# Re-timing of the feed-forward matmuls and the next chunk's Mamba preparation in the 64-slot schedule, with a new order of users for the two shared PSUM ring banks

A Trainium2 kernel in raw Bass, reviewed for correctness before it was run.

## The reference

~~~python
import numpy as np
import jax
import jax.numpy as jnp
def _softmax(x, axis=-1):
    return jax.nn.softmax(x, axis=axis)
def _gelu(x):
    return jax.nn.gelu(x, approximate=True)
def _silu(x):
    return jax.nn.silu(x)
def _sigmoid(x):
    return jax.nn.sigmoid(x)
def _layernorm(x, axis=-1, eps=1e-05):
    m = jnp.mean(x, axis=axis, keepdims=True)
    v = jnp.var(x, axis=axis, keepdims=True)
    return (x - m) / jnp.sqrt(v + eps)
def _scatter_add(tgt, idx, src, axis=0):
    return tgt.at[idx].add(src)
def _segment_sum(src, seg, n):
    return jax.ops.segment_sum(src, seg, n)
kernel_name = 'mk_sandwich_d1_jaxref_r4_68d77b'
def setup_inputs(seed: int=0):
    np.random.seed(seed)
    _w = jnp.asarray
    def _L0_attn_setup():
        import jax, jax.numpy as jnp
        import numpy as np
        B, L, D_MODEL = (2, 256, 256)
        EXPAND = 2
        D_INNER = EXPAND * D_MODEL
        D_STATE = 16
        D_CONV = 4
        DT_RANK = D_MODEL // 16
        def _mamba(x, W_in, conv_w, conv_b, W_xproj, W_dt, b_dt, A_log, D_skip, W_out):
            b, l, _ = x.shape
            xz = jnp.einsum('bld,de->ble', x, W_in)
            x_in, z = jnp.split(xz, 2, axis=-1)
            xt = jnp.transpose(x_in, (0, 2, 1))
            xt = jnp.pad(xt, ((0, 0), (0, 0), (D_CONV - 1, 0)))
            conv = jax.lax.conv_general_dilated(xt, conv_w, window_strides=(1,), padding='VALID', dimension_numbers=('NCH', 'OIH', 'NCH'), feature_group_count=D_INNER)
            conv = conv + conv_b[None, :, None]
            u = jax.nn.silu(jnp.transpose(conv, (0, 2, 1)))
            x_dbl = jnp.einsum('bld,de->ble', u, W_xproj)
            dt_lr = x_dbl[..., :DT_RANK]
            Bm = x_dbl[..., DT_RANK:DT_RANK + D_STATE]
            Cm = x_dbl[..., DT_RANK + D_STATE:]
            delta = jax.nn.softplus(jnp.einsum('blr,rd->bld', dt_lr, W_dt) + b_dt)
            A = -jnp.exp(A_log)
            dA = jnp.exp(jnp.einsum('bld,dn->bldn', delta, A))
            dBu = (delta * u)[..., None] * Bm[:, :, None, :]
            def step(h, inp):
                dA_t, dBu_t, C_t = inp
                h = dA_t * h + dBu_t
                y_t = jnp.einsum('bdn,bn->bd', h, C_t)
                return (h, y_t)
            h0 = jnp.zeros((b, D_INNER, D_STATE), x.dtype)
            _, ys = jax.lax.scan(step, h0, (jnp.swapaxes(dA, 0, 1), jnp.swapaxes(dBu, 0, 1), jnp.swapaxes(Cm, 0, 1)))
            y = jnp.swapaxes(ys, 0, 1)
            y = y + D_skip * u
            y = y * jax.nn.silu(z)
            out = jnp.einsum('bld,de->ble', y, W_out)
            return out
        key = jax.random.key(seed)
        ks = jax.random.split(key, 8)
        s = 0.02
        x = jax.random.normal(ks[0], (B, L, D_MODEL), jnp.float32)
        W_in = jax.random.normal(ks[1], (D_MODEL, 2 * D_INNER), jnp.float32) * s
        conv_w = jax.random.normal(ks[2], (D_INNER, 1, D_CONV), jnp.float32) * 0.2
        conv_b = jnp.zeros((D_INNER,), jnp.float32)
        W_xproj = jax.random.normal(ks[3], (D_INNER, DT_RANK + 2 * D_STATE), jnp.float32) * s
        W_dt = jax.random.normal(ks[4], (DT_RANK, D_INNER), jnp.float32) * DT_RANK ** (-0.5)
        b_dt = jnp.full((D_INNER,), -4.6, jnp.float32)
        A_log = jnp.log(jnp.broadcast_to(jnp.arange(1, D_STATE + 1, dtype=jnp.float32), (D_INNER, D_STATE)))
        D_skip = jnp.ones((D_INNER,), jnp.float32)
        W_out = jax.random.normal(ks[5], (D_INNER, D_MODEL), jnp.float32) * s
        return dict(x=x, W_in=W_in, conv_w=conv_w, conv_b=conv_b, W_xproj=W_xproj, W_dt=W_dt, b_dt=b_dt, A_log=A_log, D_skip=D_skip, W_out=W_out)
    _L0_attn_in = _L0_attn_setup()
    def _L0_ffn_setup():
        import jax, jax.numpy as jnp
        import numpy as np
        TOP_K = 2
        NUM_EXPERTS = 8
        key = jax.random.key(seed)
        ks = jax.random.split(key, 8)
        h, d, ds, E = (256, 128, 256, NUM_EXPERTS)
        s = 1.0 / np.sqrt(h)
        return {'x': jax.random.normal(ks[0], (2, 512, h), jnp.float32), 'router': jax.random.normal(ks[1], (h, E), jnp.float32) * s, 'experts_gate': jax.random.normal(ks[2], (E, h, d), jnp.float32) * s, 'experts_up': jax.random.normal(ks[3], (E, h, d), jnp.float32) * s, 'experts_down': jax.random.normal(ks[4], (E, d, h), jnp.float32) * (1.0 / np.sqrt(d)), 'shared_gate': jax.random.normal(ks[5], (h, ds), jnp.float32) * s, 'shared_up': jax.random.normal(ks[6], (h, ds), jnp.float32) * s, 'shared_down': jax.random.normal(ks[7], (ds, h), jnp.float32) * (1.0 / np.sqrt(ds))}
    _L0_ffn_in = _L0_ffn_setup()
    _d = {'L0_attn_x': _L0_attn_in['x'], 'L0_attn_W_in': _L0_attn_in['W_in'], 'L0_attn_conv_w': _L0_attn_in['conv_w'], 'L0_attn_conv_b': _L0_attn_in['conv_b'], 'L0_attn_W_xproj': _L0_attn_in['W_xproj'], 'L0_attn_W_dt': _L0_attn_in['W_dt'], 'L0_attn_b_dt': _L0_attn_in['b_dt'], 'L0_attn_A_log': _L0_attn_in['A_log'], 'L0_attn_D_skip': _L0_attn_in['D_skip'], 'L0_attn_W_out': _L0_attn_in['W_out'], 'L0_ffn_router': _L0_ffn_in['router'], 'L0_ffn_experts_gate': _L0_ffn_in['experts_gate'], 'L0_ffn_experts_up': _L0_ffn_in['experts_up'], 'L0_ffn_experts_down': _L0_ffn_in['experts_down'], 'L0_ffn_shared_gate': _L0_ffn_in['shared_gate'], 'L0_ffn_shared_up': _L0_ffn_in['shared_up'], 'L0_ffn_shared_down': _L0_ffn_in['shared_down']}
    _x0 = _d['L0_attn_x']
    _d['L0_attn_x'] = jax.random.normal(jax.random.fold_in(jax.random.key(seed), 1), (2, 4096, 256), dtype=_x0.dtype)
    del _x0
    return _d
def reference(L0_attn_x, L0_attn_W_in, L0_attn_conv_w, L0_attn_conv_b, L0_attn_W_xproj, L0_attn_W_dt, L0_attn_b_dt, L0_attn_A_log, L0_attn_D_skip, L0_attn_W_out, L0_ffn_router, L0_ffn_experts_gate, L0_ffn_experts_up, L0_ffn_experts_down, L0_ffn_shared_gate, L0_ffn_shared_up, L0_ffn_shared_down):
    def _L0_attn_ref(x, W_in, conv_w, conv_b, W_xproj, W_dt, b_dt, A_log, D_skip, W_out):
        import jax, jax.numpy as jnp
        import numpy as np
        B, L, D_MODEL = (2, 256, 256)
        EXPAND = 2
        D_INNER = EXPAND * D_MODEL
        D_STATE = 16
        D_CONV = 4
        DT_RANK = D_MODEL // 16
        def _mamba(x, W_in, conv_w, conv_b, W_xproj, W_dt, b_dt, A_log, D_skip, W_out):
            b, l, _ = x.shape
            xz = jnp.einsum('bld,de->ble', x, W_in)
            x_in, z = jnp.split(xz, 2, axis=-1)
            xt = jnp.transpose(x_in, (0, 2, 1))
            xt = jnp.pad(xt, ((0, 0), (0, 0), (D_CONV - 1, 0)))
            conv = jax.lax.conv_general_dilated(xt, conv_w, window_strides=(1,), padding='VALID', dimension_numbers=('NCH', 'OIH', 'NCH'), feature_group_count=D_INNER)
            conv = conv + conv_b[None, :, None]
            u = jax.nn.silu(jnp.transpose(conv, (0, 2, 1)))
            x_dbl = jnp.einsum('bld,de->ble', u, W_xproj)
            dt_lr = x_dbl[..., :DT_RANK]
            Bm = x_dbl[..., DT_RANK:DT_RANK + D_STATE]
            Cm = x_dbl[..., DT_RANK + D_STATE:]
            delta = jax.nn.softplus(jnp.einsum('blr,rd->bld', dt_lr, W_dt) + b_dt)
            A = -jnp.exp(A_log)
            dA = jnp.exp(jnp.einsum('bld,dn->bldn', delta, A))
            dBu = (delta * u)[..., None] * Bm[:, :, None, :]
            def step(h, inp):
                dA_t, dBu_t, C_t = inp
                h = dA_t * h + dBu_t
                y_t = jnp.einsum('bdn,bn->bd', h, C_t)
                return (h, y_t)
            h0 = jnp.zeros((b, D_INNER, D_STATE), x.dtype)
            _, ys = jax.lax.scan(step, h0, (jnp.swapaxes(dA, 0, 1), jnp.swapaxes(dBu, 0, 1), jnp.swapaxes(Cm, 0, 1)))
            y = jnp.swapaxes(ys, 0, 1)
            y = y + D_skip * u
            y = y * jax.nn.silu(z)
            out = jnp.einsum('bld,de->ble', y, W_out)
            return out
        return _mamba(x, W_in, conv_w, conv_b, W_xproj, W_dt, b_dt, A_log, D_skip, W_out)
    def _L0_ffn_ref(x, router, experts_gate, experts_up, experts_down, shared_gate, shared_up, shared_down):
        import jax, jax.numpy as jnp
        import numpy as np
        TOP_K = 2
        NUM_EXPERTS = 8
        b, s, h = x.shape
        E = router.shape[1]
        shared_act = jax.nn.silu(jnp.einsum('bsh,hd->bsd', x, shared_gate))
        shared_up_out = jnp.einsum('bsh,hd->bsd', x, shared_up)
        shared_out = jnp.einsum('bsd,dh->bsh', shared_act * shared_up_out, shared_down)
        router_probs = jax.nn.softmax(jnp.einsum('bsh,he->bse', x, router), axis=-1)
        topk_probs, topk_idx = jax.lax.top_k(router_probs, TOP_K)
        coef = jnp.sum(jax.nn.one_hot(topk_idx, E, dtype=x.dtype) * topk_probs[..., None], axis=2)
        coef = coef.reshape(b * s, E)
        x_flat = x.reshape(b * s, h)
        gate = jnp.einsum('th,ehd->etd', x_flat, experts_gate)
        up = jnp.einsum('th,ehd->etd', x_flat, experts_up)
        expert_out = jnp.einsum('etd,edh->eth', jax.nn.silu(gate) * up, experts_down)
        routed = jnp.einsum('eth,te->th', expert_out, coef)
        return routed.reshape(b, s, h) + shared_out
    x = L0_attn_x
    x = x + _layernorm(_L0_attn_ref(_layernorm(x, axis=-1), L0_attn_W_in, L0_attn_conv_w, L0_attn_conv_b, L0_attn_W_xproj, L0_attn_W_dt, L0_attn_b_dt, L0_attn_A_log, L0_attn_D_skip, L0_attn_W_out), axis=-1)
    x = x + _layernorm(_L0_ffn_ref(_layernorm(x, axis=-1), L0_ffn_router, L0_ffn_experts_gate, L0_ffn_experts_up, L0_ffn_experts_down, L0_ffn_shared_gate, L0_ffn_shared_up, L0_ffn_shared_down), axis=-1)
    return x
_drawn_inputs = setup_inputs
def setup_inputs(seed=0):
    import zlib
    import numpy as np
    out = dict(_drawn_inputs(seed))
    spreads = {'L0_attn_conv_b': (0.0, 0.1),
     'L0_attn_b_dt': (-4.599999904632568, 0.6),
     'L0_attn_D_skip': (1.0, 0.2)}
    factors = {'L0_attn_W_xproj': 8.0, 'L0_attn_W_dt': 8.0, 'L0_attn_A_log': 8.0}
    for name, (base, spread) in spreads.items():
        noise = np.random.default_rng([zlib.crc32(name.encode()), seed]).standard_normal(out[name].shape)
        drawn = base * np.exp(spread * noise) if base else spread * noise
        out[name] = jnp.asarray(drawn.astype(out[name].dtype))
    for name, factor in factors.items():
        out[name] = (out[name] * factor).astype(out[name].dtype)
    return out
~~~

## The kernel before

This version passed the check below.

Parts that the change does not touch are left out, as marked.

~~~python
from contextlib import ExitStack
import concourse.bass as bass
from concourse import mybir
class Stage:
    def __init__(self, sem, per):
        self.sem, self.per = sem, per
    def at(self, chunk, k=None):
        value = chunk * self.per + (self.per if k is None else k)
        return max(value, 0)
def mamba_moe_kernel(nc, x, w_in, conv_w, conv_b, w_xproj, w_dt, b_dt, a_log, d_skip, w_out,
                     router, e_gate, e_up, e_down, s_gate, s_up, s_down, out):
    f32 = mybir.dt.float32
    ALU, ACT, X = mybir.AluOpType, mybir.ActivationFunctionType, mybir.AxisListType.X
    P = 128
    BATCH, LENGTH, DM = x.shape
    DI, TAPS = conv_w.shape[0], conv_w.shape[2]
    NS = a_log.shape[1]
    RANK = w_dt.shape[0]
    E = router.shape[1]
    T = 512
    NT = T // P
    KM = DM // P
    J = DI // P
    SH = s_gate.shape[1] // P
    F = SH + E
    CHUNKS = BATCH * LENGTH // T
    EPS = 1e-5
    ROW_B, ROW_DT, ROW_C, ROW_K = 0, 32, 64, 96
    XD_ROWS = ROW_C + NS
    HTS = 2
    DAS = 2
    HS = 3
    with ExitStack() as ctx:
        def sb(name, shape, dt=f32):
            return ctx.enter_context(nc.sbuf_tensor(name, shape, dt))
        def ps(name):
            return ctx.enter_context(nc.psum_tensor(name, [P, 512], f32))
        def stage(name, per):
            return Stage(ctx.enter_context(nc.semaphore(name)), per)
        WIN = sb("w_in_sb", [P, KM, 2 * DI])
        WG = sb("w_gate_sb", [P, KM, F, P])
        WU = sb("w_up_sb", [P, KM, F, P])
        WD = sb("w_down_sb", [P, F, DM])
        WO = sb("w_out_sb", [P, J, DM])
        WX = sb("w_xproj_sb", [P, J, XD_ROWS])
        WDT = sb("w_dt_sb", [P, DI])
        WR = sb("router_sb", [P, KM, E])
        CW = sb("conv_w_sb", [P, J, TAPS])
        CB_ = sb("conv_b_sb", [P, J])
        BDT = sb("b_dt_sb", [P, J])
        DSK = sb("d_skip_sb", [P, J])
        ANEG = sb("a_neg", [P, J, NS])
        EPS4, HALF4, ONE = sb("eps", [P, NT]), sb("minus_half", [P, NT]), sb("one", [P, 1])
        MINUS4 = sb("minus_one", [P, NT])
        VE = {w: sb(f"var_eps_{w}", [P, NT]) for w in ("xa", "o", "x1", "y")}
        IDN = sb("ident", [P, P])
        DIAG = sb("diag_d", [P, J, P])
        RANKS = sb("ranks", [P, E])
        XA = sb("xa", [P, NT, DM])
        ZB = sb("z_buf", [P, J, T])
        XN = ZB[:, 0:2, :].rearrange("p j t -> p (j t)").rearrange("p (a d) -> p a d", a=NT)
        XT = ZB[:, 2:4, :]
        YI = sb("y_init", [P, NT, DI])
        HALO = sb("halo", [P, BATCH, J, TAPS - 1])
        HEAD = sb("head", [P, J, TAPS - 1])
        HEAD1, HEAD2 = sb("head1", [P, J, 2]), sb("head2", [P, J, 1])
        U = sb("u", [P, 2, J, T])
        YD = sb("y_d", [P, J, T])
        SZ = sb("silu_z", [P, 2, NT, DI])
        DL = sb("delta", [P, 2, J, T])
        XD = sb("x_dbl", [P, 2, T])
        CT = sb("c_t", [P, 2, NT, NS])
        BB = sb("b_rows", [P, 2, T])
        BU = sb("d_bu", [P, 4, 2, T])
        H = sb("h", [P, HS, J, T])
        CARRY = sb("carry", [P, BATCH, NS, J])
        YT = sb("y_t", [P, NT, DI])
        XR = sb("xr", [P, NT, DM])
        X1T = sb("x1_t", [P, KM, T])
        TG = sb("silu_gate", [P, 2, T])
        HF = sb("hidden", [P, 2, T])
        UP = sb("up", [P, 2, T])
        CB = sb("coef_rows", [P, 2, T])
        ST = {w: sb(f"stats_{w}", [P, NT, 6]) for w in ("xa", "o")}
        ST["x1"] = ST["y"] = ST["o"]
        MV = {w: sb(f"mean_var_{w}", [P, NT, 2]) for w in ("xa", "o", "x1", "y")}
        RS = {w: sb(f"rstd_{w}", [P, NT]) for w in ("xa", "o", "x1", "y")}
        MR = {w: sb(f"mean_rstd_{w}", [P, NT]) for w in ("xa", "o", "x1", "y")}
        R_SMALL = sb("r_small", [P, 4, NT])
        RMAX, RSUM, RINV, R1 = (R_SMALL[:, i, :] for i in range(4))
        RM = sb("r_mask", [P, NT, E])
        COEF = sb("coef", [P, NT, E])
        B_ROWS = nc.dram_tensor("b_rows_hbm", [2, NS, T], f32).ap()
        K_ROWS = nc.dram_tensor("coef_rows_hbm", [2, E, T], f32).ap()
        HT = [ps(f"ht{i}") for i in range(HTS)]
        DN = [ps("dn0"), ps("dn1")]
        RP, RQ, RL = (DN[0][:, 64 + 32 * i:64 + 32 * i + NT * E].rearrange("p (a e) -> p a e", a=NT)
                      for i in range(3))
        DA = [ps(f"d_a{i}") for i in range(DAS)]
        RING = [ps("ring0"), ps("ring1")]
        const_ld, xa_ld = stage("const_ld", 0), stage("xa_ld", 16)
        xr_ld, out_st = stage("xr_ld", 16), stage("out_st", 16)
        bb_ld = [stage(f"bb{i}_ld", 16 * NS // 2) for i in range(2)]
        cb_ld = [stage(f"cb{i}_ld", 16 * E // 2) for i in range(2)]
        b_out, k_out = stage("b_out", 16), stage("k_out", 16)
        zeroed, ident_made, consts = stage("zeroed", 0), stage("ident_made", 0), stage("consts", 0)
        a_exp, ffn_ld = stage("a_exp", 0), stage("ffn_ld", 0)
        ht_full = stage("ht_full", NT * NS)
        full = {w: stage(f"{w}_full", n) for w, n in dict(
            yd=J, xt=KM, xin=J, z=NT, x1t=KM, gt=F, up=F, cf=1, xd=1, ct=1, dl=J, du=NT).items()}
        o_full, rt_full = stage("o_full", NT), stage("rt_full", 1)
        down = stage("down", F)
        ex = stage("ex", NS * J)
        yd, yinit, xt = stage("yd", J), stage("yinit", NT), stage("xt", KM)
        rstd = {w: stage(f"rstd_{w}_s", 2) for w in ("xa", "o", "x1", "y")}
        softplus = stage("softplus", J)
        halo = stage("halo_s", J)
        x1t, tg, up = stage("x1t_s", KM), stage("tg_s", F), stage("up_s", F)
        rex, cff = stage("rex", 1), stage("cff", 1)
        xd, ct = stage("xd_s", 1), stage("ct_s", 1)
        tap0 = stage("tap0", J)
        shift = {w: stage(f"shift_{w}", 1 if w == "o" else 2) for w in ("xa", "o", "x1", "y")}
        stream = {w: stage(f"stream_{w}", NT) for w in ("o", "y")}
        scan, add_c, carry = stage("scan", NS * J), stage("add_c", NS * NT), stage("carry_s", NS)
        stats = {w: stage(f"stats_{w}_s", 2 * NT) for w in ("xa", "o", "x1", "y")}
        norm = {w: stage(f"norm_{w}", NT) for w in ("xa", "x1")}
        resid = {w: stage(f"resid_{w}", NT) for w in ("o", "y")}
        y_gate = stage("y_gate", NT)
        conv, u_s, sz = stage("conv", J * TAPS), stage("u_s", J), stage("sz", NT)
        RT_STEPS = 18
        rt = stage("rt", RT_STEPS)
        bu = stage("bu", 2 * NS)
        hf = stage("hf", SH + 2 * E)
        du = stage("du", J)
        head = stage("head_s", 6)
        def hf_done(k):
            return k + 1 if k < SH else SH + 2 * (k + 1 - SH)
        def up_used(k):
            return k + 1 if k < SH else hf_done(k) - 1
        SLOTS = NS * NT
        XIN_PE, TAP0_ACT = (5, 6, 9, 10), (6, 7, 10, 11)
        TAP = ((7, 7, 8), (8, 9, 9), (11, 11, 11), (12, 12, 13))
        YD_PE, YD_ACT, OUT_PE = (3, 3, 4, 4), (4, 4, 5, 5), 6
        Z_PE = (12, 14, 17, 18)
        SILU = {11: [("u", 0), ("u", 1)], 15: [("u", 2), ("u", 3), ("z", 0), ("z", 1)], 19: [("z", 2), ("z", 3)]}
        X1T_PE, GATE_PE = 18, 19
        XD_PE, CF_PE, CT_PE = 24, 25, 56
        DU_PE, DU_ACT = (26, 32, 33, 34), (27, 33, 34, 35)
        DL_PE, DL_ACT = (40, 41, 48, 49), (42, 42, 50, 50)
        DU_POOL = (44, 45, 52, 53)
        def gate_slot(f):
            return GATE_PE + 8 * (f // 2) + f % 2
        def silu_slot(f):
            return GATE_PE + 8 * (f // 2) + 2
        def up_slot(f):
            return gate_slot(f) + 3
        def hf_slot(f):
            return gate_slot(f) + 5
        def down_slot(f):
            return gate_slot(f) + 7
        MIDDLE = ([("xd", 1, 0, 0), ("cf", -1, 0, 1), ("du", 1, 0, 0)],
                  [("du", 1, 1, 0), ("du", 1, 2, 1), ("du", 1, 3, 0)],
                  [("dl", 1, 0, 0), ("dl", 1, 1, 1)], [("dl", 1, 2, 0), ("dl", 1, 3, 1)], [("ct", 1, 0, 0)])
        RING_USE = [("xt", 1, 0, 0), ("xt", 1, 1, 1)]
        RING_USE += [("yd", -1, j, j % 2) for j in range(J)]
        RING_USE += [("xin", 1, j, j % 2) for j in range(J)] + [("z", 1, a, a % 2) for a in range(NT)]
        for pair in range(F // 2):
            RING_USE += [(what, -1, 2 * pair + i, i) for what in ("gt", "up") for i in range(2)] + MIDDLE[pair]
        ring_free = {"yd": (yd, 1), "xt": (xt, 1), "xin": (conv, TAPS), "z": (sz, 1),
                     "gt": (tg, 1), "up": (up, 1), "cf": (cff, 1), "xd": (xd, 1), "ct": (ct, 1),
                     "dl": (softplus, 1), "du": (yinit, 1)}
        def ring_place(what, k):
            return next(i for i, use in enumerate(RING_USE) if use[0] == what and use[2] == k)
        def ring_bank(what, k):
            return RING[RING_USE[ring_place(what, k)][3]]
        def ring_user_before(s, lo, what, k):
            at = ring_place(what, k)
            back, bank = 0, RING_USE[at][3]
            while lo - back >= -2:
                at -= 1
                if at < 0:
                    at, back = len(RING_USE) - 1, back + 1
                before, part, kb, bank_before = RING_USE[at]
                if bank_before == bank and 0 <= lo - back + part < CHUNKS:
                    freed, per = ring_free[before]
                    return freed.sem, freed.at(s - back + part, per * (kb + 1))
            return xt.sem, 0
        def run(body):
            for s in range(-2, CHUNKS + 2):
                body(s, s, s % 2)
        def parts(lo):
            return exists(lo), exists(lo - 1), exists(lo + 1)
        def exists(chunk):
            return 0 <= chunk < CHUNKS
        def tokens(dram, batch, index):
            return dram[batch, bass.ds(index * T, T), :].rearrange("(a p) d -> p a d", p=P)
        block = ctx.enter_context(nc.Block())
        @block.sync
        def _(sp):
            loads = [
                (WIN[:, :, :], w_in.rearrange("(k p) c -> p k c", p=P)),
                (CW[:, :, :], conv_w.rearrange("(j p) o k -> p j (o k)", p=P)),
                (CB_[:, :], conv_b.rearrange("(j p) -> p j", p=P)),
                (BDT[:, :], b_dt.rearrange("(j p) -> p j", p=P)),
                (DSK[:, :], d_skip.rearrange("(j p) -> p j", p=P)),
                (ANEG[:, :, :], a_log.rearrange("(j p) n -> p j n", p=P)),
                (WDT[ROW_DT:ROW_DT + RANK, :], w_dt),
            ]
            ffn_loads = [
                (WO[:, :, :], w_out.rearrange("(j p) c -> p j c", p=P)),
                (WR[:, :, :], router.rearrange("(k p) e -> p k e", p=P)),
            ]
            for k in range(KM):
                rows = slice(k * P, (k + 1) * P)
                for dst, shared, experts in ((WG, s_gate, e_gate), (WU, s_up, e_up)):
                    ffn_loads.append((dst[:, k, 0:SH, :], shared[rows, :].rearrange("p (g f) -> p g f", g=SH)))
                    ffn_loads.append((dst[:, k, SH:F, :], experts[:, rows, :].rearrange("e p f -> p e f")))
            ffn_loads.append((WD[:, 0:SH, :], s_down.rearrange("(g p) c -> p g c", p=P)))
            ffn_loads.append((WD[:, SH:F, :], e_down.rearrange("e p c -> p e c")))
            sp.dma_start(XA[:, :, :], tokens(x, 0, 0)).then_inc(xa_ld.sem, 16)
            with nc.allow_non_contiguous_dma(reason="512 values each"):
                for dst, src in loads:
                    sp.dma_start(dst, src).then_inc(const_ld.sem, 16)
            sp.wait_ge(zeroed.sem, 1)
            wx = w_xproj.rearrange("(j p) c -> p j c", p=P)
            for row, col in ((ROW_B, RANK), (ROW_DT, 0), (ROW_C, RANK + NS)):
                width = RANK if row == ROW_DT else NS
                sp.dma_start(WX[:, :, row:row + width], wx[:, :, col:col + width])\
# ... lines 229 to 232 left out
            def b_store(c, r):
                sp.wait_ge(xd.sem, xd.at(c))
                sp.dma_start(B_ROWS[r, :, :], XD[ROW_B:ROW_B + NS, r, :]).then_inc(b_out.sem, 16)
            def b_row(c, r, n):
# ... lines 237 to 253 left out
            def over_partitions(row):
                return row.unsqueeze(1).to_broadcast([1, P, T])
            def body(s, lo, r, half):
                with_scan, ffn, prep = parts(lo)
                for t in range(SLOTS):
# ... lines 259 to 272 left out
                    if ffn and t == 4:
                        again, stored = tokens(x, 1 - r, half + r - 1), out_st.at(s - 2)
                        sp.wait_ge(out_st.sem, stored)
                        sp.dma_start(XR[:, :, :], again)\
                          .then_inc(xr_ld.sem, 16)
                    if ffn and t in (CF_PE + 2, CF_PE + 3):
                        coef_row(s - 1, 1 - r, t - CF_PE - 2)
                    for e in range(2, E):
                        if ffn and t == hf_slot(SH + e - 2) + 1:
                            coef_row(s - 1, 1 - r, e)
                    if prep and t == XD_PE + 2:
                        b_store(s + 1, 1 - r)
            for s in range(-2, CHUNKS + 2):
                body(s, s, s % 2, s // 2)
            sp.wait_ge(out_st.sem, out_st.at(CHUNKS - 1))
        IDENT_MADE = 2 + E
        CONST_LOADS, FFN_LOADS = (7 + 3) * 16, (2 + 4 * KM + 2) * 16
        @block.tensor
        def _(pe):
# ... lines 292 to 340 left out
            def skip_u(s, lo, a):
                pe.wait_ge(*ring_user_before(s, lo, "du", a))
                for j in range(J):
                    last = nc.tensor.matmul(ring_bank("du", a)[:, j * P:(j + 1) * P],
                                            U[:, (s + 1) % 2, j, a * P:(a + 1) * P], DIAG[:, j, :],
                                            start=True, stop=True)
                last.then_inc(full["du"].sem, 1)
            def transpose_state(c, q):
                n, a = q // NT, q % NT
# ... lines 350 to 374 left out
            def ffn_part(s, lo, t):
# ... lines 376 to 385 left out
                if t == X1T_PE:
                    pe.wait_ge(norm["x1"].sem, norm["x1"].at(c))
                    for k in range(KM):
# ... lines 389 to 391 left out
                        last.then_inc(full["x1t"].sem, 1)
                if t == GATE_PE:
                    pe.wait_ge(x1t.sem, x1t.at(c))
                    pe.wait_ge(resid["o"].sem, resid["o"].at(c))
# ... lines 396 to 401 left out
                for f in range(F):
                    if t == gate_slot(f):
                        pe.wait_ge(*ring_user_before(s, lo, "gt", f))
                        bank = ring_bank("gt", f)
                        for k in range(KM):
                            last = nc.tensor.matmul(bank[:, :], WG[:, k, f, :], X1T[:, k, :],
                                                    start=(k == 0), stop=(k == KM - 1))
                        last.then_inc(full["gt"].sem, 1)
                    if t == up_slot(f):
                        pe.wait_ge(*ring_user_before(s, lo, "up", f))
                        bank = ring_bank("up", f)
                        for k in range(KM):
                            last = nc.tensor.matmul(bank[:, :], WU[:, k, f, :], X1T[:, k, :],
                                                    start=(k == 0), stop=(k == KM - 1))
                        last.then_inc(full["up"].sem, 1)
                    if t == down_slot(f):
                        down_part(c, f)
                if t == CF_PE:
                    pe.wait_ge(rt.sem, rt.at(c))
                    pe.wait_ge(*ring_user_before(s, lo, "cf", 0))
                    bank = ring_bank("cf", 0)
                    for a in range(NT):
                        last = nc.tensor.matmul(bank[0:E, a * P:(a + 1) * P], COEF[:, a, :],
                                                IDN[:, :], start=True, stop=True)
                    last.then_inc(full["cf"].sem, 1)
            def down_part(c, f):
                pe.wait_ge(hf.sem, hf.at(c, hf_done(f)))
# ... lines 429 to 436 left out
            def prep_part(s, lo, o, t):
# ... lines 438 to 443 left out
                for a in range(NT):
                    if t == Z_PE[a]:
# ... lines 446 to 450 left out
                        last.then_inc(full["z"].sem, 1)
                if t == XD_PE:
                    pe.wait_ge(*ring_user_before(s, lo, "xd", 0))
                    for j in range(J):
                        pe.wait_ge(u_s.sem, u_s.at(c, j + 1))
                        last = nc.tensor.matmul(ring_bank("xd", 0)[0:XD_ROWS, :], WX[:, j, :], U[:, o, j, :],
                                                start=(j == 0), stop=(j == J - 1))
                    last.then_inc(full["xd"].sem, 1)
                for j in range(J):
                    if t == DL_PE[j]:
                        if j == 0:
                            pe.wait_ge(xd.sem, xd.at(c))
                        pe.wait_ge(*ring_user_before(s, lo, "dl", j))
                        nc.tensor.matmul(ring_bank("dl", j)[:, :],
                                         WDT[ROW_DT:ROW_DT + RANK, j * P:(j + 1) * P],
                                         XD[ROW_DT:ROW_DT + RANK, o, :], start=True, stop=True)\
                          .then_inc(full["dl"].sem, 1)
                for a in range(NT):
                    if t == DU_PE[a]:
                        skip_u(s, lo, a)
                if t == CT_PE:
                    pe.wait_ge(*ring_user_before(s, lo, "ct", 0))
                    for a in range(NT):
                        last = nc.tensor.matmul(ring_bank("ct", 0)[:, a * NS:(a + 1) * NS],
                                                XD[ROW_C:ROW_C + NS, o, a * P:(a + 1) * P],
                                                IDN[ROW_C:ROW_C + NS, ROW_C:ROW_C + NS],
                                                start=True, stop=True)
                    last.then_inc(full["ct"].sem, 1)
            run(body)
        @block.scalar
        def _(act):
# ... lines 482 to 531 left out
            def ffn_part(s, lo, o, t):
# ... lines 533 to 543 left out
                if t == X1T_PE + 1:
                    for k in range(KM):
                        act.wait_ge(full["x1t"].sem, full["x1t"].at(c, k + 1))
                        act.wait_ge(full["up"].sem, full["up"].at(c - 1))
                        nc.scalar.activation(X1T[:, k, :], DN[k][:, :], ACT.Copy)\
                          .then_inc(x1t.sem, 1)
                if t == GATE_PE + 2:
                    act.wait_ge(rt.sem, rt.at(c, 2))
                    nc.scalar.activation(RP[:, :, :], RP[:, :, :], ACT.Exp).then_inc(rex.sem, 1)
                for f in range(F):
                    if t == silu_slot(f):
                        act.wait_ge(full["gt"].sem, full["gt"].at(c, f + 1))
                        act.wait_ge(hf.sem, hf.at(c, up_used(f - 2)) if f >= 2 else hf.at(c - 1, up_used(F + f - 2)))
                        nc.scalar.activation(TG[:, f % 2, :], ring_bank("gt", f)[:, :], ACT.Silu)\
                          .then_inc(tg.sem, 1)
                    if t == up_slot(f) + 1:
                        act.wait_ge(full["up"].sem, full["up"].at(c, f + 1))
                        nc.scalar.activation(UP[:, f % 2, :], ring_bank("up", f)[:, :], ACT.Copy)\
                          .then_inc(up.sem, 1)
                if t == CF_PE + 1:
                    act.wait_ge(full["cf"].sem, full["cf"].at(c))
                    nc.scalar.activation(XD[ROW_K:ROW_K + E, o, :], ring_bank("cf", 0)[0:E, :],
                                         ACT.Copy).then_inc(cff.sem, 1)
            def prep_part(s, lo, o, t):
# ... lines 568 to 573 left out
                for j in range(J):
                    if t == TAP0_ACT[j]:
# ... lines 576 to 580 left out
                        nc.scalar.activation(U[:, o, j, TAPS - 1:], ring_bank("xin", j)[:, TAPS - 1:], ACT.Identity,
                                             bias=CB_[:, j:j + 1], scale=CW[:, j, TAPS - 1:])\
                          .then_inc(tap0.sem, 1)
                for what, k in SILU.get(t, ()):
                    if what == "u":
                        act.wait_ge(conv.sem, conv.at(c, TAPS * (k + 1)))
                        nc.scalar.activation(U[:, o, k, :], U[:, o, k, :], ACT.Silu).then_inc(u_s.sem, 1)
                    else:
                        act.wait_ge(full["z"].sem, full["z"].at(c, k + 1))
                        act.wait_ge(full["yd"].sem, full["yd"].at(s - 1))
                        nc.scalar.activation(SZ[:, o, k, :], ring_bank("z", k)[:, :], ACT.Silu).then_inc(sz.sem, 1)
                if t == XD_PE + 1:
                    act.wait_ge(full["xd"].sem, full["xd"].at(c))
                    act.wait_ge(b_out.sem, b_out.at(c - 2))
                    nc.scalar.activation(XD[0:XD_ROWS, o, :], ring_bank("xd", 0)[0:XD_ROWS, :], ACT.Copy)\
                      .then_inc(xd.sem, 1)
                for j in range(J):
                    if t == DL_ACT[j]:
                        act.wait_ge(full["dl"].sem, full["dl"].at(c, j + 1))
                        act.wait_ge(du.sem, du.at(c - 2))
                        nc.scalar.activation(DL[:, o, j, :], ring_bank("dl", j)[:, :], ACT.Softplus,
                                             bias=BDT[:, j:j + 1]).then_inc(softplus.sem, 1)
                for a in range(NT):
                    if t == DU_ACT[a]:
                        act.wait_ge(full["du"].sem, full["du"].at(c, a + 1))
                        act.wait_ge(add_c.sem, add_c.at(c - 1, a + 1))
                        nc.scalar.activation(YI[:, a, :], ring_bank("du", a)[:, :], ACT.Copy)\
                          .then_inc(yinit.sem, 1)
                if t == CT_PE + 1:
                    act.wait_ge(full["ct"].sem, full["ct"].at(c))
                    act.wait_ge(add_c.sem, add_c.at(c - 2))
                    nc.scalar.activation(CT[:, o, :, :].rearrange("p a n -> p (a n)"),
                                         ring_bank("ct", 0)[:, 0:NT * NS], ACT.Copy).then_inc(ct.sem, 1)
            run(body)
        @block.vector
        def _(dve):
# ... lines 617 to 642 left out
            def add_state(c, r, q):
                n, a = q // NT, q % NT
                dve.wait_ge(ht_full.sem, ht_full.at(c, q + 1))
                if n == 0:
                    dve.wait_ge(yinit.sem, yinit.at(c, a + 1))
                    dve.wait_ge(ct.sem, ct.at(c))
                    dve.wait_ge(y_gate.sem, y_gate.at(c - 1, a + 1))
                else:
# ... lines 651 to 675 left out
            def dn(a):
                return DN[a // 2][:, (a % 2) * DM:(a % 2 + 1) * DM]
            def body(s, lo, r):
                with_scan, ffn, prep = parts(lo)
# ... lines 680 to 707 left out
            def over(t):
                return t.unsqueeze(2).to_broadcast([P, NT, E])
            def route(c, i):
                if i == 2:
                    dve.wait_ge(rex.sem, rex.at(c))
                elif i > 0:
                    dve.wait_ge(rt.sem, rt.at(c, i))
                logits = DN[0][:, 0:NT * E].rearrange("p (a e) -> p a e", a=NT)
                if i == 0:
                    dve.wait_ge(rt_full.sem, rt_full.at(c))
                    last = nc.vector.tensor_reduce(RMAX, logits, X, ALU.max)
                elif i == 1:
                    last = nc.vector.tensor_tensor(RP[:, :, :], logits, over(RMAX), ALU.subtract)
                elif i == 2:
                    last = nc.vector.tensor_reduce(RSUM, RP[:, :, :], X, ALU.add)
                elif i == 3:
                    last = nc.vector.reciprocal(RINV, RSUM)
                elif i == 4:
                    last = nc.vector.tensor_tensor(RP[:, :, :], RP[:, :, :], over(RINV), ALU.mult)
                elif i in (5, 11):
                    src = RP if i == 5 else RL
                    last = nc.vector.tensor_reduce(R1, src[:, :, :], X, ALU.max)
                elif i in (6, 12):
                    src = RP if i == 6 else RL
                    last = nc.vector.tensor_tensor(RQ[:, :, :], src[:, :, :], over(R1), ALU.is_equal)
                elif i in (7, 13):
                    last = nc.vector.tensor_tensor(RQ[:, :, :], RQ[:, :, :], RANKS[:, :].unsqueeze(1).to_broadcast([P, NT, E]), ALU.mult)
                elif i in (8, 14):
                    last = nc.vector.tensor_reduce(R1, RQ[:, :, :], X, ALU.max)
                elif i in (9, 15):
                    dst = RM if i == 9 else RQ
                    last = nc.vector.tensor_tensor(dst[:, :, :], RQ[:, :, :], over(R1), ALU.is_equal)
                elif i == 10:
                    last = nc.vector.scalar_tensor_tensor(RL[:, :, :], RM[:, :, :], -4.0, RP[:, :, :],
                                                          ALU.mult, ALU.add)
                elif i == 16:
                    last = nc.vector.tensor_tensor(RM[:, :, :], RM[:, :, :], RQ[:, :, :], ALU.add)
                else:
                    last = nc.vector.tensor_tensor(COEF[:, :, :], RM[:, :, :], RP[:, :, :], ALU.mult)
                last.then_inc(rt.sem, 1)
            def ffn_part(c, t):
                if t in (8, 11):
                    a = 0 if t == 8 else 2
                    dve.wait_ge(o_full.sem, o_full.at(c, a + 2))
                    moments("o", c, a, dn(a))
                    moments("o", c, a + 1, dn(a + 1))
                    if a == 2:
                        moments_end("o", c)
                if t in (13, 14):
                    for a in (2 * t - 26, 2 * t - 25):
                        add_stream_o(c, a)
                if t == 15:
                    for a in range(NT):
                        dve.wait_ge(resid["o"].sem, resid["o"].at(c, a + 1))
                        moments("x1", c, a, XR[:, a, :])
                    moments_end("x1", c)
                if t == GATE_PE + 1:
                    route(c, 0)
                    route(c, 1)
                if t in (GATE_PE + 3, GATE_PE + 4):
                    for i in range(8):
                        route(c, 8 * (t - GATE_PE - 3) + 2 + i)
                if t in (61, 62):
                    dve.wait_ge(down.sem, down.at(c))
                    for a in (2 * t - 122, 2 * t - 121):
                        moments("y", c, a, dn(a))
                    if t == 62:
                        moments_end("y", c)
            def conv_part(c, o, t):
                for j in range(J):
                    for i in range(TAPS - 1):
                        if t != TAP[j][i]:
                            continue
                        bank = ring_bank("xin", j)
                        if i == 0:
                            dve.wait_ge(tap0.sem, tap0.at(c, j + 1))
                            dve.wait_ge(head.sem, head.at(c))
                            nc.vector.scalar_tensor_tensor(U[:, o, j, 0:TAPS - 1], bank[:, 0:TAPS - 1],
                                                           CW[:, j, TAPS - 1:], HEAD[:, j, :],
                                                           ALU.mult, ALU.add).then_inc(conv.sem, 1)
                        k = TAPS - 2 - i
                        back = TAPS - 1 - k
                        dve.wait_ge(conv.sem, conv.at(c, TAPS * j + i + 1))
                        nc.vector.scalar_tensor_tensor(U[:, o, j, back:], bank[:, 0:T - back], CW[:, j, k:k + 1],
                                                       U[:, o, j, back:], ALU.mult, ALU.add)\
                          .then_inc(conv.sem, 1)
            run(body)
        @block.gpsimd
        def _(pool):
            nc.gpsimd.memset(IDN[:, :], 0.0).then_inc(ident_made.sem, 1)
            pool.wait_ge(ident_made.sem, 1)
            nc.gpsimd.affine_select(out=IDN[:, :], in_=IDN[:, :], compare_op=ALU.not_equal, fill=1.0,
                                    base=0, pattern=[[-1, P]], channel_multiplier=1)\
              .then_inc(ident_made.sem, 1)
            for e in range(E):
                nc.gpsimd.memset(RANKS[:, e:e + 1], float(E - e)).then_inc(ident_made.sem, 1)
            pool.wait_ge(zeroed.sem, 1)
            pool.wait_ge(consts.sem, 1)
            def before_chunk(c, o):
                def taps(k, width):
                    return CW[:, :, k:k + 1].to_broadcast([P, J, width])
                pool.wait_ge(halo.sem, halo.at(c - 2))
                pool.wait_ge(conv.sem, conv.at(c - 1))
                nc.gpsimd.tensor_tensor(HEAD[:, :, :], HALO[:, o, :, :], taps(0, 3), ALU.mult).then_inc(head.sem, 1)
                nc.gpsimd.tensor_tensor(HEAD1[:, :, :], HALO[:, o, :, 1:], taps(1, 2), ALU.mult)\
                  .then_inc(head.sem, 1)
                nc.gpsimd.tensor_tensor(HEAD2[:, :, :], HALO[:, o, :, 2:], taps(2, 1), ALU.mult)\
                  .then_inc(head.sem, 1)
                pool.wait_ge(head.sem, head.at(c, 3))
                nc.gpsimd.tensor_tensor(HEAD[:, :, 0:2], HEAD[:, :, 0:2], HEAD1[:, :, :], ALU.add)\
                  .then_inc(head.sem, 1)
                pool.wait_ge(head.sem, head.at(c, 4))
                nc.gpsimd.tensor_tensor(HEAD[:, :, 0:1], HEAD[:, :, 0:1], HEAD2[:, :, :], ALU.add)\
                  .then_inc(head.sem, 1)
                pool.wait_ge(head.sem, head.at(c, 5))
                nc.gpsimd.tensor_tensor(HEAD[:, :, :], HEAD[:, :, :],
                                        CB_[:, :].unsqueeze(2).to_broadcast([P, J, TAPS - 1]), ALU.add)\
                  .then_inc(head.sem, 1)
            def rstd_of(w, c):
                used = (norm if w in norm else resid)[w]
                pool.wait_ge(stats[w].sem, stats[w].at(c))
                pool.wait_ge(used.sem, used.at(c - 1))
                nc.gpsimd.tensor_tensor(VE[w][:, :], MV[w][:, :, 1], EPS4[:, :], ALU.add)\
                  .then_inc(rstd[w].sem, 1)
                pool.wait_ge(rstd[w].sem, rstd[w].at(c, 1))
                nc.gpsimd.tensor_tensor(RS[w][:, :], VE[w][:, :], HALF4[:, :], ALU.pow)\
                  .then_inc(rstd[w].sem, 1)
# ... lines 835 to 843 left out
            def inflow(s, n, h):
                pool.wait_ge(bb_ld[n % 2].sem, bb_ld[n % 2].at(s, 16 * (n // 2 + 1)))
                if n == 0:
                    pool.wait_ge(du.sem, du.at(s, 2 * h + 2))
                if n < 2:
                    pool.wait_ge(scan.sem, scan.at(s - 1, (n + NS - 2) * J + 2 * h + 2))
# ... lines 850 to 854 left out
            def body(s, lo, r):
                with_scan, ffn, prep = parts(lo)
                o = 1 - r
                for t in range(SLOTS):
# ... lines 859 to 873 left out
                    for f in range(F):
                        if ffn and t == hf_slot(f):
                            hidden(s - 1, f)
                    if prep and t == 1:
# ... lines 878 to 884 left out
            def hidden(c, f):
                pool.wait_ge(tg.sem, tg.at(c, f + 1))
                pool.wait_ge(up.sem, up.at(c, f + 1))
                pool.wait_ge(down.sem, down.at(c, f - 1))
                nc.gpsimd.tensor_tensor(HF[:, f % 2, :], TG[:, f % 2, :], UP[:, f % 2, :], ALU.mult).then_inc(hf.sem, 1)
# ... lines 890 to 895 left out
            def prep_part(c, s, o, t):
                for j in range(J):
                    if t == DU_POOL[j]:
                        pool.wait_ge(softplus.sem, softplus.at(c, j + 1))
                        pool.wait_ge(full["xd"].sem, full["xd"].at(c))
                        pool.wait_ge(full["du"].sem, full["du"].at(c))
                        nc.gpsimd.tensor_tensor(U[:, o, j, :], DL[:, o, j, :], U[:, o, j, :], ALU.mult)\
                          .then_inc(du.sem, 1)
                if t in (60, 62):
                    inflow(c, 0, (t - 60) // 2)
            run(body)
_INS = ["L0_attn_x", "L0_attn_W_in", "L0_attn_conv_w", "L0_attn_conv_b", "L0_attn_W_xproj",
# ... lines 908 to 910 left out
def kernel(**inputs):
# ... lines 912 to 917 left out
    for name in _INS:
        a = _np.ascontiguousarray(inputs[name])
        arrays[name + "_in"] = a
        args.append(nc.dram_tensor(name + "_in", a.shape, _mybir.dt.from_np(a.dtype),
                                   kind="ExternalInput").ap())
    shape = inputs["L0_attn_x"].shape
    args.append(nc.dram_tensor("out", shape, _mybir.dt.float32, kind="ExternalOutput").ap())
    mamba_moe_kernel(nc, *args)
    r = _run(nc, [arrays], core_ids=[0])
    return r.results[0]["out"]
~~~

## The change

The change spreads the ten gate/up/down groups evenly, one every four slots, with gate always on ring bank 0 and up on bank 1. The next chunk's x_proj, C transpose, D-skip and delta matmuls go into the gaps between groups. `RING_USE` is rebuilt from a `MIDDLE` dict, so each ring matmul still waits for the release of the previous user of its bank. The C transpose and delta steps move well before the end of the chunk, and the final layernorm moments move one slot later to follow the last down projection.

~~~diff
--- before.py
+++ after.py
@@ -143,30 +143,30 @@
         YD_PE, YD_ACT, OUT_PE = (3, 3, 4, 4), (4, 4, 5, 5), 6
         Z_PE = (12, 14, 17, 18)
         SILU = {11: [("u", 0), ("u", 1)], 15: [("u", 2), ("u", 3), ("z", 0), ("z", 1)], 19: [("z", 2), ("z", 3)]}
         X1T_PE, GATE_PE = 18, 19
-        XD_PE, CF_PE, CT_PE = 24, 25, 56
-        DU_PE, DU_ACT = (26, 32, 33, 34), (27, 33, 34, 35)
-        DL_PE, DL_ACT = (40, 41, 48, 49), (42, 42, 50, 50)
-        DU_POOL = (44, 45, 52, 53)
+        XD_PE, CF_PE, CT_PE = 21, 25, 26
+        DU_PE, DU_ACT = (29, 30, 33, 34), (30, 31, 34, 35)
+        DL_PE, DL_ACT = (37, 37, 41, 41), (38, 38, 42, 42)
+        DU_POOL = (44, 45, 48, 49)
         def gate_slot(f):
-            return GATE_PE + 8 * (f // 2) + f % 2
+            return GATE_PE + 4 * f
         def silu_slot(f):
-            return GATE_PE + 8 * (f // 2) + 2
+            return GATE_PE + 4 * f + 1
         def up_slot(f):
+            return gate_slot(f) + 1
+        def hf_slot(f):
             return gate_slot(f) + 3
-        def hf_slot(f):
+        def down_slot(f):
             return gate_slot(f) + 5
-        def down_slot(f):
-            return gate_slot(f) + 7
-        MIDDLE = ([("xd", 1, 0, 0), ("cf", -1, 0, 1), ("du", 1, 0, 0)],
-                  [("du", 1, 1, 0), ("du", 1, 2, 1), ("du", 1, 3, 0)],
-                  [("dl", 1, 0, 0), ("dl", 1, 1, 1)], [("dl", 1, 2, 0), ("dl", 1, 3, 1)], [("ct", 1, 0, 0)])
+        MIDDLE = {0: [("xd", 1, 0, 0)], 1: [("cf", -1, 0, 0), ("ct", 1, 0, 1)],
+                  2: [("du", 1, 0, 0), ("du", 1, 1, 1)], 3: [("du", 1, 2, 0), ("du", 1, 3, 1)],
+                  4: [("dl", 1, 0, 0), ("dl", 1, 1, 1)], 5: [("dl", 1, 2, 0), ("dl", 1, 3, 1)]}
         RING_USE = [("xt", 1, 0, 0), ("xt", 1, 1, 1)]
         RING_USE += [("yd", -1, j, j % 2) for j in range(J)]
         RING_USE += [("xin", 1, j, j % 2) for j in range(J)] + [("z", 1, a, a % 2) for a in range(NT)]
-        for pair in range(F // 2):
-            RING_USE += [(what, -1, 2 * pair + i, i) for what in ("gt", "up") for i in range(2)] + MIDDLE[pair]
+        for k in range(F):
+            RING_USE += [("gt", -1, k, 0), ("up", -1, k, 1)] + MIDDLE.get(k, [])
         ring_free = {"yd": (yd, 1), "xt": (xt, 1), "xin": (conv, TAPS), "z": (sz, 1),
                      "gt": (tg, 1), "up": (up, 1), "cf": (cff, 1), "xd": (xd, 1), "ct": (ct, 1),
                      "dl": (softplus, 1), "du": (yinit, 1)}
         def ring_place(what, k):
@@ -766,13 +766,13 @@
                     route(c, 1)
                 if t in (GATE_PE + 3, GATE_PE + 4):
                     for i in range(8):
                         route(c, 8 * (t - GATE_PE - 3) + 2 + i)
-                if t in (61, 62):
+                if t in (62, 63):
                     dve.wait_ge(down.sem, down.at(c))
-                    for a in (2 * t - 122, 2 * t - 121):
+                    for a in (2 * t - 124, 2 * t - 123):
                         moments("y", c, a, dn(a))
-                    if t == 62:
+                    if t == 63:
                         moments_end("y", c)
             def conv_part(c, o, t):
                 for j in range(J):
                     for i in range(TAPS - 1):
~~~

## The check

The check is the build for the chip, then a run in the instruction-level simulator with its race detector on. The run must end, and the outputs must be finite and agree with the reference within bounds. The ways it can end:

A. it passes
B. a data race: two accesses to the same memory (SBUF, PSUM or DRAM) that nothing orders, a PSUM bank conflict among them
C. a semaphore race: a wait that different increments can meet, or an increment or clear that is not ordered with a wait and can change what the wait sees
D. deadlock or hang: instructions wait on each other for ever, whether the build finds the cycle, the simulator stops, or the run times out
E. NaN or inf turns up in an output or on the way
F. wrong values: finite, but they differ from the reference by more than the check allows
G. a read of memory that was never written or still holds another tile's data, or an access out of bounds
H. the build refuses the kernel: no space, an operand or instruction that the hardware rules do not allow, or a check of the builder such as low-precision accumulation
I. the chip stops the program with an error

## The review, before the run

**Slots.** Here F = 10. Gate runs at 19+4f, silu and up at 20+4f, the up copy at 21+4f, hidden at 22+4f and down at 24+4f. The last down is at slot 60, and the y moments are at 62 and 63 behind `down.at(c)`. All slots fit within 64.

**Ring order against issue order.** TensorE issues gt0 19, up0 20, xd 21, gt1 23, up1 24, cf 25, ct 26, gt2 27, up2 28, du0 29, du1 30, and so on to dl2/dl3 41. `RING_USE` lists each bank's users in the same order. Each release (`tg`, `up`, `xd`, `cff`, `ct`, `yinit`, `softplus`) is issued by ScalarE at a matching later slot. No bank hazard or cycle was found in the visible lines.

**SBUF double buffers.**
- HF: `down.at(c, f - 1)` covers reuse.
- TG and UP: the silu wait on `up_used(f - 2)` covers both, since the up copy follows it in ScalarE order.
- U in place: Pool waits for `full["xd"]` and `full["du"]` before the multiply.
- YI: waits for `add_c.at(c - 1, a + 1)`.
- CT: waits for `add_c.at(c - 2)`, and those adds finish early in the body.
- DL: ScalarE waits for `du.at(c - 2)`.
- Expert coefficients: cf still waits for `rt.at(c)`, and `coef_row` slots follow `CF_PE` and `hf_slot`.

**XD, written by ScalarE and read by TensorE.** ScalarE writes `XD[0:XD_ROWS, o, :]` at slot 22 and increments `xd`. TensorE reads `XD[ROW_C:ROW_C + NS, o, ...]` for ct. The only explicit TensorE wait on that copy is in the delta step: `if j == 0: pe.wait_ge(xd.sem, xd.at(c))`.

Formerly delta was at slot 40 and ct at 56, so ct inherited that wait. Now ct is at 26 and delta at 37. The ct block has only `pe.wait_ge(*ring_user_before(s, lo, "ct", 0))`, which protects the PSUM bank and not XD.

In a full body, gt1 at slot 23 waits for the release of xd on bank 0, so ct is ordered indirectly. That needs `ffn` to be true.

At s = -1, `parts(-1)` gives with_scan false, ffn false and prep true. No gt1, up1 or cf is issued. For ct, `ring_user_before` skips up1 and up0, because chunk -2 does not exist, and stops at z3. It returns `sz.at(0, 4)` = 4.

ScalarE makes that fourth increment at slot 19, before its XD copy at 22. TensorE therefore runs the xd matmul and then the ct matmuls with nothing ordering them after the copy. The read covers partitions 64–79 of buffer 0, which ScalarE is about to write. Unless hidden code zeroes XD, those bytes are also unwritten, so NaN could follow.

At s = 0, ffn is still false and the same explicit wait is missing.

**DN[0], a second suspect.** RP, RQ and RL live in columns 64–159 of DN[0], and VectorE routes there at slots 20–23. `down_part(c, 0)` writes that bank. It used to run at slot 26, after cf at 25 had made TensorE wait for `rt.at(c)`. It now runs at 24, before that wait.

The visible wait, `hf.at(c, hf_done(f))`, depends on TG and UP and not on the end of routing. Unless omitted lines order the two, down matmuls overlap routing at s = 1. The Trainium skill's "PSUM — Partial Sum Buffer" says that two engines in the same bank and quadrant at once is a collision. This comes later than the XD fault.

**Other checks.** Shapes, dtypes and operand partitions are unchanged. Semaphore increments per chunk are unchanged. The arithmetic is unchanged once ordering holds.

**Least trusted place.** The `if t == CT_PE:` block on TensorE in the warm-up body s = -1. It should wait for `xd.at(c)` itself.

A 4%, B 81%, C 2%, D 3%, E 4%, F 2%, G 3%, H 1%, I 0%

Forecast: B

## The result

The version read memory that it had not written, or went out of bounds.

~~~text
RuntimeError: Attempt to read data for sbuf tensor x_dbl (id: 41) accessed memory that's uninitialized
~~~

## The repair

A later version passed the same check. Against the failing version:

~~~diff
--- before.py
+++ after.py
@@ -463,18 +463,19 @@
                         pe.wait_ge(*ring_user_before(s, lo, "dl", j))
                         nc.tensor.matmul(ring_bank("dl", j)[:, :],
                                          WDT[ROW_DT:ROW_DT + RANK, j * P:(j + 1) * P],
                                          XD[ROW_DT:ROW_DT + RANK, o, :], start=True, stop=True)\
                           .then_inc(full["dl"].sem, 1)
                 for a in range(NT):
                     if t == DU_PE[a]:
                         skip_u(s, lo, a)
                 if t == CT_PE:
+                    pe.wait_ge(xd.sem, xd.at(c))
                     pe.wait_ge(*ring_user_before(s, lo, "ct", 0))
                     for a in range(NT):
                         last = nc.tensor.matmul(ring_bank("ct", 0)[:, a * NS:(a + 1) * NS],
                                                 XD[ROW_C:ROW_C + NS, o, a * P:(a + 1) * P],
                                                 IDN[ROW_C:ROW_C + NS, ROW_C:ROW_C + NS],
                                                 start=True, stop=True)
                     last.then_inc(full["ct"].sem, 1)
             run(body)
         @block.scalar
~~~

## Why

**Fault.** The change moved the C transpose ahead of the only explicit TensorE wait on the x_proj copy. In the old table, `XD_PE, CF_PE, CT_PE = 24, 25, 56` and `DL_PE` began at 40. TensorE therefore passed `if j == 0: pe.wait_ge(xd.sem, xd.at(c))` in the delta step before it reached ct. The new values are `21, 25, 26` for xd, cf and ct, with delta from 37, so ct runs first. The `if t == CT_PE:` block then had one wait of its own, `pe.wait_ge(*ring_user_before(s, lo, "ct", 0))`. That wait protects the PSUM bank, while the block reads `XD[ROW_C:ROW_C + NS, o, a * P:(a + 1) * P]`.

**Order of events at s = -1** (c = 0, only `prep` true):
- ct has index 20 in `RING_USE`, on bank 1. Walking back on that bank, up1 (18) and up0 (15) belong to chunk -2, which does not exist. The walk stops at z3 (13).
- The value returned is `sz.at(0, 4)` = 4. The xd entry (16) is on bank 0, so it is never considered.
- ScalarE raises `sz` to 4 at slot 19. Its copy into `XD[0:XD_ROWS, o, :]` comes later, at slot 22, and also waits for `full["xd"]`.
- TensorE issues the xd matmuls at slot 21 and can issue ct as soon as `sz` is 4. Rows 64–79 of this half of XD have not been written yet, and the simulator refuses the read of `x_dbl`.

At s = 0, `ffn` is still false. The ring wait is `sz.at(1, 4)` = 8, so the printed waits leave the same gap for the other half of XD. The scan of chunk 0 also runs in that body, and its omitted TensorE waits may or may not close the gap. From s = 1, gt1 at slot 23 waits on bank 0's previous user, xd, which is `xd.at(s + 1)` = `xd.at(c)`. Full bodies are therefore ordered by accident of the ring, and only the two warm-up bodies lack that order.

**Repair.** The single added line `pe.wait_ge(xd.sem, xd.at(c))` makes ct wait for the increment attached to the ScalarE copy itself. This cures the fault, because the read now follows the write in every body. It forms no cycle with the copy's own waits. The copy needs `full["xd"]`, which TensorE issues at slot 21 before ct, and `b_out.at(c - 2)`, which belongs to an earlier chunk. From s = 1 the wait is already satisfied.

The repair leaves the slot functions, `MIDDLE`, the ring order and the moments at slots 62 and 63 as the change made them. They are not at fault in this check. The bank choice did help to expose the gap: with ct on bank 0, the walk at s = -1 would have stopped at xd (not run).

**Not settled.** The message names the tensor but no instruction or trip. That the reader is ct rests on the repair touching only ct. That it happened at s = -1 rests on the count above. The log also does not show whether the race detector would have reported the same pair had the read been allowed.

## On a chip

It would do harm on a chip when ct wins the race: the transpose would pass on whatever SBUF held, and C for chunk 0 would be wrong (for chunk 1 too, if its gap is open) with no error from this ordering. This rests on the code and on the Trainium skill's "Trainium Architecture — The Big Picture", which says that engines run in parallel, synchronise only through semaphores, and that unsynchronised access to the same memory is a real hazard. No chip run is shown.

## The review in hindsight

The review named the cause, the block, the warm-up body and the exact line that the repair added, but chose B with 81% and gave G 3%. The step that decided the cause was working out `ring_user_before` for ct at s = -1 and comparing slot 19 with slot 22.

The letter was lost at this sentence: "Unless hidden code zeroes XD, those bytes are also unwritten, so NaN could follow." It had the deciding fact but tied it to case E and did not weigh a refused read. At s = -1 the late copy is the first visible write of that half of XD, and at s = 0 the same holds for the other half. A read that overtakes a first write is a read of unwritten memory as well as a race, and the refusal can come before any race report. The gap can exist only in those two bodies, so G deserved far more weight.

The second suspect, DN[0], did not come true: the repaired version passed with `down_part` and its slots unchanged. The review had made it depend on the omitted lines and ranked it second.

## What to carry to other kernels

When a schedule change moves a consumer earlier, list every buffer it reads and find the wait that covers each one. A wait inherited from an earlier instruction on the same engine disappears when the order is swapped. A wait that frees the output bank need not cover the input operand. Trace the warm-up trips separately, because work skipped there can carry the ordering that full trips rely on, and an overtaken first write can show up in the simulator as an uninitialised read.
